# A change to a kernel

A Trainium2 kernel in raw Bass. Each change is traced through the code before it is run; then its result is given, and at the end why.

## The inputs

The reference program's inputs, by name, type and shape:

~~~text
x: float32 [4, 512, 512]
ctx_1024: float32 [4, 512, 256]
L0_xattn_in_proj_w: float32 [512, 256]
L0_xattn_conv_w: float32 [512, 4]
L0_xattn_conv_b: float32 [512]
L0_xattn_x_proj_w: float32 [48, 512]
L0_xattn_dt_proj_w: float32 [512, 16]
L0_xattn_dt_proj_b: float32 [512]
L0_xattn_A_log: float32 [512, 16]
L0_xattn_D: float32 [512]
L0_ffn_w_gate: float32 [2048, 512]
L0_ffn_w_up: float32 [2048, 512]
L0_ffn_w_down: float32 [512, 2048]
~~~

## The kernel

This version passes the check below. Parts that the changes do not touch are left out, as marked.

~~~python
from contextlib import ExitStack
import numpy as np
import concourse.bass as bass
from concourse import mybir
P = 128
BATCH, SEQ, DIM = 4, 512, 512
CTX = 256
CHAN = 512
NST = 16
TAPS = 4
RANK = 16
HID = 2048
EPS = 1e-5
L = 256
HALVES = SEQ // L
UNITS = BATCH * HALVES
ET = CHAN // P
# ... lines 18 to 45 stand in the diff
        wdt = sb("wdt", [RANK, CHAN])
        cw = sb("cw", [P, ET, TAPS])
        cb = sb("cb", [P, ET])
        dtb = sb("dtb", [P, ET])
        decay = sb("decay", [P, ET, NST])
        dhalf = sb("dhalf", [P, ET])
# ... lines 52 to 54 left out
        ctxs = sb("ctxs", [P, CT, L])
        xch = sb("xch", [P, ET, DIM])
        xin = sb("xin", [P, ET, TAPS - 1 + L])
        nohead = sb("nohead", [P, ET, TAPS - 1])
        u2 = sb("u2", [P, ET, L])
        tmp = sb("tmp", [P, ET, L])
        zs = sb("zs", [P, ET, L])
        xdbl = sb("xdbl", [RANK + 2 * NST, L])
        delta = [sb(f"delta{h}", [P, ET, L]) for h in range(2)]
        du = [sb(f"du{h}", [P, ET, L]) for h in range(2)]
# ... lines 65 to 77 stand in the diff
        zr = sb("zr", [P, ET])
        znb = sb("znb", [P, ET])
        yst = sb("yst", [P, TT, 6])
# ... lines 81 to 97 stand in the diff
        consts_made = sem("consts_made")
        decay_made = sem("decay_made")
        zeros_made = sem("zeros_made")
        proj_done = sem("proj_done")
        xdbl_done = sem("xdbl_done")
# ... lines 103 to 110 stand in the diff
        uth_ready = sem("uth_ready")
        xdbl_ready = sem("xdbl_ready")
        dt_read = sem("dt_read")
        soft_step = sem("soft_step")
        z_ready = sem("z_ready")
# ... lines 116 to 121 stand in the diff
        conv_started = sem("conv_started")
        conv_step = sem("conv_step")
# ... lines 124 to 137 stand in the diff
        yg_ready = sem("yg_ready")
# ... lines 139 to 144 stand in the diff
        block = stack.enter_context(nc.Block())
        def schedule(eng, unit):
            unit(0, 0, False)
            unit(0, 1, False)
            unit(1, 0, False)
            with eng.Fori(0, BATCH - 2) as i:
# ... lines 151 to 155 left out
        def parts(u, inside, jp):
            scans = inside or u < UNITS
            prepares = inside or u < UNITS - 1
            w, q = (u - 1, jp - LAG) if jp >= LAG else (u - 2, SLOTS - LAG + jp)
            feeds = inside or 0 <= w < UNITS
            return scans, prepares, (w, q) if feeds else None
        @block.sync
        def _(sp):
            def load_ctx(u):
                wait(sp, proj_done, 2 * u)
                sp.dma_start(ctxs[:], ctx_t[bass.ds(u, 1)].rearrange("o p c t -> (o p) c t")).then_inc(ctx_loaded, 16)
            def load_xch(b):
# ... lines 168 to 175 stand in the diff
                wait(sp, input_ready, NST * u + 2 * (jp - 1))
                wait(sp, scaled, NST * u + 2 * (jp - 1))
                src = bc_rows[bass.ds(u, 1), :, 2 * jp:2 * jp + 2, :].rearrange("o a n t -> o a (n t)")
                sp.dma_start(bc[jp % 2][:].rearrange("p a n t -> p a (n t)"),
                             src.broadcast_to([P, 2, 2 * L])).then_inc(bc_loaded[jp % 2], 16)
            def store_rows(u):
                sp.wait_ge(xdbl_ready, u + 1)
                sp.dma_start(bc_rows[bass.ds(u, 1)].rearrange("o a n t -> (o a n) t"),
                             xdbl[RANK:, :]).then_inc(rows_stored, 16)
# ... lines 185 to 203 stand in the diff
                    scans, prepares, ffn = parts(u, inside, jp)
                    if prepares and jp == 0:
                        load_ctx(u + 1)
                        if h == 1:
# ... lines 208 to 213 stand in the diff
                        if scans and (inside or u >= 2):
                            load_x2(u, h)
                    if prepares and jp == 4:
                        store_rows(u + 1)
                    if prepares and jp >= SLOTS - 2:
# ... lines 219 to 224 stand in the diff
        def _(pe):
# ... lines 226 to 232 stand in the diff
                                              win[:, c, et * P:(et + 1) * P], ctxs[:, c, :],
                                              start=(c == 0), stop=(c == CT - 1))
                    if et % 2 == 1:
                        mm.then_inc(proj_done, 1)
            def project_x(u):
                pe.wait_ge(u_ready, u + 1)
                pe.wait_ge(xin_ready, 2 * u + 1)
                for et in range(ET):
                    mm = nc.tensor.matmul(ps_misc[0][0:RANK + 2 * NST, 0:L], wx[:, et, :], u2[:, et, :],
                                          start=(et == 0), stop=(et == ET - 1))
                mm.then_inc(xdbl_done, 1)
            def project_dt(u):
                pe.wait_ge(xin_ready, 2 * u + 2)
                pe.wait_ge(xdbl_ready, u + 1)
                for et in range(ET):
                    mm = nc.tensor.matmul(ps_misc[1 - et // 2][:, (et % 2) * L:(et % 2 + 1) * L],
                                          wdt[:, et * P:(et + 1) * P], xdbl[0:RANK, :], start=True, stop=True)
                    if et % 2 == 1:
                        mm.then_inc(dt_done, 1)
# ... lines 252 to 258 stand in the diff
                                                 ident[:])
                    mm.then_inc(yt_done, 1)
            def transpose_norm(u, h):
                rows = gate[h][:].rearrange("p e t -> p (e t)").rearrange("p (t d) -> p t d", t=TT)
                for t in range(TT):
                    pe.wait_ge(xh_ready, 2 * u + t + 1)
                    for k in range(DT):
# ... lines 266 to 298 stand in the diff
            project_dt(0)
            pe.wait_ge(consts_made, 4)
            def unit(b, h, inside):
                u = HALVES * b + h
# ... lines 303 to 314 stand in the diff
                        project_in(u + 1)
                    if prepares and jp == 4:
                        project_x(u + 1)
                    if prepares and jp == 5:
                        project_dt(u + 1)
# ... lines 320 to 326 stand in the diff
                wait(act, conv_step, (TAPS - 1) * u)
                nc.scalar.activation(xin[:, :, 0:TAPS - 1], xin[:, :, L:L + TAPS - 1] if h else nohead[:],
                                     ACT.Copy).then_inc(head_ready, 1)
                act.wait_ge(head_ready, u + 1)
                for i in range(2):
                    act.wait_ge(proj_done, 2 * u + i + 1)
                    nc.scalar.activation(xin[:, 2 * i:2 * i + 2, TAPS - 1:],
                                         ps_misc[i][:].rearrange("p (e t) -> p e t", e=2), ACT.Copy).then_inc(xin_ready, 1)
            def start_conv(u):
                act.wait_ge(xin_ready, 2 * (u + 1))
                wait(act, xdbl_done, u)
                wait(act, du_ready, u)
                wait(act, acc_started, u)
                for et in range(ET):
                    a = nc.scalar.activation(u2[:, et, :], xin[:, et, 0:L], ACT.Identity, scale=cw[:, et, 0:1],
                                             bias=cb[:, et:et + 1])
                a.then_inc(conv_started, 1)
            def tanh_u(u):
                act.wait_ge(conv_step, (TAPS - 1) * (u + 1))
                wait(act, delta_ready, u)
                nc.scalar.activation(tmp[:], u2[:], ACT.Tanh, scale=0.5).then_inc(uth_ready, 1)
            def norm_z(u, h, b):
                act.wait_ge(znb_ready, b + 1)
                wait(act, zgate_ready, u)
                for et in range(ET):
                    a = nc.scalar.activation(zs[:, et, :], xch[:, et, h * L:(h + 1) * L], ACT.Identity,
                                             scale=zr[:, et:et + 1], bias=znb[:, et:et + 1])
                a.then_inc(z_ready, 1)
            def tanh_z(u):
                act.wait_ge(z_ready, u + 1)
                act.wait_ge(u_ready, u + 1)
                nc.scalar.activation(tmp[:], zs[:], ACT.Tanh, scale=0.5).then_inc(zth_ready, 1)
            def take_rows(u):
                act.wait_ge(xdbl_done, u + 1)
                wait(act, rows_stored, 16 * u)
                wait(act, dt_done, 2 * u)
                nc.scalar.activation(xdbl[:], ps_misc[0][0:RANK + 2 * NST, 0:L], ACT.Copy, scale=0.5).then_inc(xdbl_ready, 1)
            def soften(u, h):
                act.wait_ge(zgate_ready, u + 1)
                for et in range(ET):
                    if et % 2 == 0:
                        act.wait_ge(dt_done, 2 * u + et // 2 + 1)
                    src = ps_misc[1 - et // 2][:, (et % 2) * L:(et % 2 + 1) * L]
                    nc.scalar.activation(delta[h][:, et, :], src, ACT.Relu, bias=dtb[:, et:et + 1])
                    a = nc.scalar.activation(tmp[:, et, :], src, ACT.Abs, bias=dtb[:, et:et + 1])
                    if et % 2 == 1:
                        a.then_inc(dt_read, 1)
                act.wait_ge(dt_read, 2 * (u + 1))
                nc.scalar.activation(tmp[:], tmp[:], ACT.Exp, scale=-1.0).then_inc(soft_step, 1)
                act.wait_ge(soft_step, 2 * u + 1)
                nc.scalar.activation(tmp[:], tmp[:], ACT.Ln, bias=1.0).then_inc(soft_step, 1)
            def start_acc(u, h):
                act.wait_ge(u_ready, u + 1)
                wait(act, yg_ready, u - 1)
                for et in range(ET):
                    a = nc.scalar.activation(acc[h][:, et, :], u2[:, et, :], ACT.Copy, scale=dhalf[:, et:et + 1])
                a.then_inc(acc_started, 1)
# ... lines 384 to 399 stand in the diff
                rows = gate[h][:].rearrange("p e t -> p (e t)").rearrange("p (t d) -> p t d", t=TT)
                for t in range(TT):
# ... lines 402 to 411 stand in the diff
            act.wait_ge(decay_made, 1)
            nc.scalar.activation(decay[:], decay[:], ACT.Copy, scale=-1.0).then_inc(decay_made, 1)
            nc.scalar.activation(dhalf[:], dhalf[:], ACT.Copy, scale=0.5).then_inc(decay_made, 1)
            act.wait_ge(zeros_made, 3)
            act.wait_ge(decay_made, 3)
# ... lines 417 to 436 stand in the diff
                        decays(u + 1, 1 - h, 0)
                    if jp == 0 and (inside or 0 < u <= UNITS):
                        norm_y(u - 1, 1 - h)
                    if jp == LAG - 1 and (inside or 0 < u <= UNITS):
                        take_norm(u - 1)
                    if prepares:
# ... lines 443 to 457 left out
        def _(pool):
            def rstd_z(b):
                pool.wait_ge(stats_step, 2 * (b + 1))
                wait(pool, z_ready, HALVES * b)
                nc.gpsimd.tensor_tensor(zr[:], zmv[:, :, 1], epsilon[:], ALU.add).then_inc(rstd_step, 1)
                pool.wait_ge(rstd_step, 2 * b + 1)
                nc.gpsimd.tensor_tensor(zr[:], zr[:], neghalf[:], ALU.pow).then_inc(rstd_step, 1)
            def rstd_y(u):
                pool.wait_ge(ystats_step, 2 * (u + 1))
                wait(pool, xh_ready, 2 * u)
# ... lines 468 to 482 stand in the diff
            pool.wait_ge(consts_made, 3)
            pool.affine_select(out=ident[:], in_=ident[:], compare_op=ALU.not_equal, fill=1.0, base=0,
# ... lines 485 to 490 stand in the diff
                    scans, prepares, ffn = parts(u, inside, jp)
                    if jp == 0 and (inside or 0 < u <= UNITS):
# ... lines 493 to 500 stand in the diff
        @block.vector
        def _(dve):
            def stats_z(b):
                dve.wait_ge(xch_loaded, 16 * (b + 1))
                wait(dve, znb_ready, b)
                for et in range(ET):
                    i = nc.vector.bn_stats(zst[:, et, :], xch[:, et, :])
# ... lines 508 to 510 left out
                for et in range(ET):
                    i = nc.vector.bn_aggr(zmv[:, et, :], zst[:, et, :])
                i.then_inc(stats_step, 1)
            def shift_z(b):
                dve.wait_ge(rstd_step, 2 * (b + 1))
                nc.vector.scalar_tensor_tensor(znb[:], zmv[:, :, 0], -1.0, zr[:], ALU.mult, ALU.mult).then_inc(znb_ready, 1)
            def convolve(u, taps):
                for tap in taps:
# ... lines 519 to 522 left out
                    for et in range(ET):
                        i = nc.vector.scalar_tensor_tensor(u2[:, et, :], xin[:, et, tap:tap + L], cw[:, et, tap:tap + 1],
                                                           u2[:, et, :], ALU.mult, ALU.add)
                    i.then_inc(conv_step, 1)
            def silu_u(u):
                dve.wait_ge(uth_ready, u + 1)
                nc.vector.scalar_tensor_tensor(u2[:], tmp[:], 1.0, u2[:], ALU.add, ALU.mult).then_inc(u_ready, 1)
            def silu_z(u, h):
                dve.wait_ge(zth_ready, u + 1)
                wait(dve, xht_done, 2 * (u - 1))
                nc.vector.scalar_tensor_tensor(gate[h][:], tmp[:], 1.0, zs[:], ALU.add, ALU.mult).then_inc(zgate_ready, 1)
            def step_u(u, h):
                dve.wait_ge(soft_step, 2 * (u + 1))
# ... lines 536 to 578 stand in the diff
                for t in range(TT):
                    dve.wait_ge(x2_ready, 2 * u + t + 1)
                    i = nc.vector.bn_stats(yst[:, t, :], x2[h][:, t, :])
                i.then_inc(ystats_step, 1)
                dve.wait_ge(ystats_step, 2 * u + 1)
                wait(dve, ynb_ready, u)
                nc.vector.memset(waiter[:], 0.0)
                for t in range(TT):
                    i = nc.vector.bn_aggr(ymv[:, t, :], yst[:, t, :])
                i.then_inc(ystats_step, 1)
# ... lines 589 to 611 stand in the diff
            convolve(0, range(1, TAPS))
# ... lines 613 to 659 stand in the diff
def program(nc, shapes):
    ins = [nc.dram_tensor(f"in_{name}", shape, F32, kind="ExternalInput").ap() for name, shape in shapes]
    out = nc.dram_tensor("out_0", (BATCH, SEQ, DIM), F32, kind="ExternalOutput").ap()
    build(nc, *ins, out)
def kernel(x, ctx_1024, L0_xattn_in_proj_w, L0_xattn_conv_w, L0_xattn_conv_b, L0_xattn_x_proj_w, L0_xattn_dt_proj_w,
           L0_xattn_dt_proj_b, L0_xattn_A_log, L0_xattn_D, L0_ffn_w_gate, L0_ffn_w_up, L0_ffn_w_down):
    import concourse.bacc as bacc
    from concourse.bass_utils import run_bass_kernel_spmd
    def tiled(a):
# ... lines 669 to 674 stand in the diff
        "w_in": tiled(np.asarray(L0_xattn_in_proj_w).T),
        "conv_w": tiled(L0_xattn_conv_w),
        "conv_b": tiled(L0_xattn_conv_b),
        "w_x": tiled(np.asarray(L0_xattn_x_proj_w).T),
        "w_dt": np.asarray(L0_xattn_dt_proj_w).T,
# ... lines 680 to 687 stand in the diff
    nc = bacc.Bacc("TRN2", target_bir_lowering=False, num_devices=1, dynamic_dma_scratch_size=2048)
    program(nc, [(name, a.shape) for name, a in arrays.items()])
    r = run_bass_kernel_spmd(nc, [{f"in_{name}": a for name, a in arrays.items()}], core_ids=[0])
    return np.asarray(r.results[0]["out_0"])
~~~

## The check

Each version is built for the chip and then run in the instruction-level simulator with its race detector on. The run must end, and the outputs must be finite and agree with the reference within bounds. A version can fail by a data race, a semaphore race, a deadlock, NaN or inf, wrong values, a read of memory that it has not written, or a refusal by the build. The simulator fills memory that was never written with NaN and refuses most reads of bytes that still belong to an earlier tile. The race detector takes semaphore waits and drains, with what follows from them, as order. Queue order serves between TensorE's matmuls and transposes, except in the row-tile case below; on another engine it does not order a compute instruction's write after an earlier compute instruction's read, whatever the distance. It also counts as data races, when nothing orders them, two engines on one PSUM bank and 32-partition quadrant, reads included; two matmuls from different row tiles of one tiling mode into one bank and quadrant; and two Pool instructions in which different Q7 cores both read or both write the same 16 partitions, the cores being counted from each operand's start partition. A wait on an engine's compute instruction covers its earlier compute instructions. Most reads of SBUF or PSUM bytes last written under another tensor's name are refused, padding included.

## Change 1, to the kernel above

~~~diff
--- before.py
+++ after.py
@@ -18,28 +18,32 @@
 CT = CTX // P
 DT = DIM // P
 TT = L // P
+HT = HID // P
 SLOTS = 8
 LAG = 2
 XBUF = 4
-PAD = L + 1
+GU = 2 * DT * P
+EARLY = 8
 F32 = mybir.dt.float32
+F32R = mybir.dt.float32r
 ALU = mybir.AluOpType
 ACT = mybir.ActivationFunctionType
 def wait(eng, sem, count):
     if not isinstance(count, int) or count > 0:
         eng.wait_ge(sem, count)
-def build(nc, ctx_t, x, w_in, conv_w, conv_b, w_x, w_dt, dt_b, a_log, d_skip, w_gate, w_up, w_down, out):
+def build(nc, ctx_t, x, w_in, conv_w, conv_b, w_x, w_dt, dt_b, a_log, d_skip, w_gu, w_down, out):
     x_chan = x.rearrange("b (e p) t -> b p e t", p=P)
     x_tok = x.rearrange("b (h t p) d -> (b h) p t d", p=P, t=TT)
     out_tok = out.rearrange("b (h t p) d -> (b h) p t d", p=P, t=TT)
+    low_parts = nc.dram_tensor("low_parts", (HT, P, GU), F32, kind="Internal").ap()
     bc_rows = nc.dram_tensor("bc_rows", (UNITS, 2, NST, L), F32, kind="Internal").ap()
     with ExitStack() as stack:
-        def sb(name, shape):
-            return stack.enter_context(nc.sbuf_tensor(name, shape, F32))
+        def sb(name, shape, dtype=F32):
+            return stack.enter_context(nc.sbuf_tensor(name, shape, dtype))
         def sem(name):
             return stack.enter_context(nc.semaphore(name))
-        wg = sb("wg", [P, DT, HID])
-        wu = sb("wu", [P, DT, HID])
+        whigh = sb("whigh", [P, HT, GU], F32R)
+        wlow = [sb(f"wlow{i}", [P, GU], F32R) for i in range(2)]
         wd = sb("wd", [P, HID // P, DIM])
         win = sb("win", [P, CT, CHAN])
         wx = sb("wx", [P, ET, RANK + 2 * NST])
@@ -65,13 +69,16 @@
         gate = [sb(f"gate{h}", [P, ET, L]) for h in range(2)]
         acc = [sb(f"acc{h}", [P, ET, L]) for h in range(2)]
         x2 = [sb(f"x2{h}", [P, TT, DIM]) for h in range(2)]
-        da = [sb(f"da{i}", [P, ET, PAD]) for i in range(2)]
-        st = [sb(f"st{i}", [P, ET, PAD]) for i in range(XBUF)]
-        carry = sb("carry", [P, NST, ET])
+        st = [sb(f"st{i}", [P, ET, L]) for i in range(XBUF)]
+        pair = sb("pair", [P, ET, L])
+        carry = sb("carry", [P, ET, NST])
+        first = sb("first", [P, ET, NST])
+        passed = sb("passed", [P, ET, NST])
         bc = [sb(f"bc{i}", [P, 2, 2, L]) for i in range(2)]
-        xht = sb("xht", [P, DT, L])
-        th = [sb(f"th{i}", [P, 2 * L]) for i in range(2)]
-        gu = [sb(f"gu{i}", [P, 2 * L]) for i in range(2)]
+        xhigh = sb("xhigh", [P, DT, L], F32R)
+        xlow = sb("xlow", [P, DT, L], F32R)
+        th = [sb(f"th{i}", [P, L]) for i in range(2)]
+        gu = [sb(f"gu{i}", [P, L]) for i in range(2)]
         waiter = sb("waiter", [P, 1])
         zst = sb("zst", [P, ET, 6])
         zmv = sb("zmv", [P, ET, 2])
@@ -81,17 +88,20 @@
         ymv = sb("ymv", [P, TT, 2])
         yr = sb("yr", [P, TT])
         ynb = sb("ynb", [P, TT])
-        ps_gate = [stack.enter_context(nc.psum_tensor(f"ps_gate{i}", [P, 2 * L], F32)) for i in range(2)]
-        ps_up = [stack.enter_context(nc.psum_tensor(f"ps_up{i}", [P, 2 * L], F32)) for i in range(2)]
+        ps_gu = [stack.enter_context(nc.psum_tensor(f"ps_gu{i}", [P, 2 * L], F32)) for i in range(2)]
+        ps_da = [stack.enter_context(nc.psum_tensor(f"ps_da{i}", [P, 2, L], F32)) for i in range(2)]
         ps_down = [stack.enter_context(nc.psum_tensor(f"ps_down{i}", [P, DIM], F32)) for i in range(TT)]
         ps_misc = [stack.enter_context(nc.psum_tensor(f"ps_misc{i}", [P, 2 * L], F32)) for i in range(2)]
         small_loaded = sem("small_loaded")
-        wg_loaded = sem("wg_loaded")
-        wu_loaded = sem("wu_loaded")
+        raw_loaded = [sem(f"raw_loaded{i}") for i in range(2)]
+        high_made = sem("high_made")
+        low_made = sem("low_made")
+        low_stored = [sem(f"low_stored{i}") for i in range(2)]
+        wlow_loaded = [sem(f"wlow_loaded{i}") for i in range(2)]
         wd_loaded = sem("wd_loaded")
         ctx_loaded = sem("ctx_loaded")
         xch_loaded = sem("xch_loaded")
-        x2_loaded = sem("x2_loaded")
+        x2_loaded = [sem(f"x2_loaded{h}") for h in range(2)]
         rows_stored = sem("rows_stored")
         bc_loaded = [sem(f"bc_loaded{i}") for i in range(2)]
         out_stored = sem("out_stored")
@@ -103,8 +113,7 @@
         dt_done = sem("dt_done")
         yt_done = sem("yt_done")
         xht_done = sem("xht_done")
-        gate_done = sem("gate_done")
-        up_done = sem("up_done")
+        gateup_done = sem("gateup_done")
         down_done = sem("down_done")
         xin_ready = sem("xin_ready")
         head_ready = sem("head_ready")
@@ -116,6 +125,7 @@
         zth_ready = sem("zth_ready")
         acc_started = sem("acc_started")
         decays_ready = sem("decays_ready")
+        first_ready = sem("first_ready")
         xh_ready = sem("xh_ready")
         xht_ready = sem("xht_ready")
         tanh_ready = sem("tanh_ready")
@@ -124,14 +134,17 @@
         rstd_step = sem("rstd_step")
         yrstd_step = sem("yrstd_step")
         scaled = sem("scaled")
+        paired = sem("paired")
         u_ready = sem("u_ready")
         delta_ready = sem("delta_ready")
         du_ready = sem("du_ready")
         stats_step = sem("stats_step")
         znb_ready = sem("znb_ready")
         zgate_ready = sem("zgate_ready")
+        first_made = sem("first_made")
+        passed_on = sem("passed_on")
+        input_ready = sem("input_ready")
         seeded = sem("seeded")
-        input_ready = sem("input_ready")
         scanned = sem("scanned")
         saved = sem("saved")
         added = sem("added")
@@ -139,6 +152,7 @@
         x2_ready = sem("x2_ready")
         ystats_step = sem("ystats_step")
         ynb_ready = sem("ynb_ready")
+        xlow_ready = sem("xlow_ready")
         silu_ready = sem("silu_ready")
         gu_ready = sem("gu_ready")
         out_ready = sem("out_ready")
@@ -168,8 +182,10 @@
                 wait(sp, z_ready, HALVES * b)
                 sp.dma_start(xch[:], x_chan[bass.ds(b, 1)].rearrange("o p e t -> (o p) e t")).then_inc(xch_loaded, 16)
             def load_x2(u, h):
+                if isinstance(u, int) and u < 2:
+                    sp.wait_ge(low_made, HT)
                 wait(sp, out_stored, 16 * (u - 1))
-                sp.dma_start(x2[h][:], x_tok[bass.ds(u, 1)].rearrange("o p t d -> (o p) t d")).then_inc(x2_loaded, 16)
+                sp.dma_start(x2[h][:], x_tok[bass.ds(u, 1)].rearrange("o p t d -> (o p) t d")).then_inc(x2_loaded[h], 16)
             def load_bc(u, jp):
                 if jp == 0:
                     sp.wait_ge(rows_stored, 16 * (u + 1))
@@ -185,19 +201,24 @@
             def store_out(w, h):
                 sp.wait_ge(out_ready, 2 * (w + 1))
                 sp.dma_start(out_tok[bass.ds(w, 1)].rearrange("o p t d -> (o p) t d"), x2[h][:]).then_inc(out_stored, 16)
+            def load_raw(tile):
+                wait(sp, low_made, tile - 1)
+                sp.dma_start(x2[tile % 2][:].rearrange("p t d -> p (t d)"), w_gu[tile]).then_inc(raw_loaded[tile % 2], 16)
+            def store_low(tile):
+                sp.wait_ge(low_made, tile + 1)
+                sp.dma_start(low_parts[tile], wlow[tile % 2][:].bitcast(F32)).then_inc(low_stored[tile % 2], 16)
             load_ctx(0)
             for dst, src in ((win, w_in), (cw, conv_w), (cb, conv_b), (dtb, dt_b), (decay, a_log), (dhalf, d_skip),
                              (wx, w_x), (wdt, w_dt)):
                 sp.dma_start(dst[:], src).then_inc(small_loaded, 16)
             load_xch(0)
+            for tile in range(EARLY):
+                load_raw(tile)
+                if tile >= 2:
+                    store_low(tile - 2)
             store_rows(0)
             load_bc(0, 0)
             load_bc(0, 1)
-            load_x2(0, 0)
-            load_x2(1, 1)
-            sp.dma_start(wg[:], w_gate).then_inc(wg_loaded, 16)
-            sp.dma_start(wu[:], w_up).then_inc(wu_loaded, 16)
-            sp.dma_start(wd[:], w_down).then_inc(wd_loaded, 16)
             def unit(b, h, inside):
                 u = HALVES * b + h
                 for jp in range(SLOTS):
@@ -208,6 +229,22 @@
                             load_xch(b + 1)
                     if scans and jp < SLOTS - 2:
                         load_bc(u, jp + 2)
+                    if not inside and u == 0:
+                        share = (HT - EARLY) // SLOTS
+                        for tile in range(EARLY + jp * share, EARLY + (jp + 1) * share):
+                            load_raw(tile)
+                            store_low(tile - 2)
+                        some = slice(jp * HT // SLOTS, (jp + 1) * HT // SLOTS)
+                        sp.dma_start(wd[:, some, :], w_down[:, some, :]).then_inc(wd_loaded, 16)
+                        if jp == SLOTS - 1:
+                            store_low(HT - 2)
+                            store_low(HT - 1)
+                            load_x2(0, 0)
+                            load_x2(1, 1)
+                            for i in range(2):
+                                sp.wait_ge(low_stored[0], 16 * HT // 2)
+                                sp.wait_ge(low_stored[1], 16 * HT // 2)
+                                sp.dma_start(wlow[i][:].bitcast(F32), low_parts[i]).then_inc(wlow_loaded[i], 16)
                     if ffn and ffn[1] == 1:
                         if inside or u >= 2:
                             store_out(u - 2, h)
@@ -219,6 +256,8 @@
                         load_bc(u + 1, jp - (SLOTS - 2))
             schedule(sp, unit)
             store_out(UNITS - 1, (UNITS - 1) % 2)
+            for i in range(2):
+                sp.wait_ge(low_stored[i], 16 * HT // 2)
             sp.wait_ge(rows_stored, 16 * UNITS)
             sp.wait_ge(out_stored, 16 * UNITS)
         @block.tensor
@@ -226,7 +265,7 @@
             def project_in(u):
                 pe.wait_ge(ctx_loaded, 16 * (u + 1))
                 wait(pe, dt_read, 2 * u)
-                wait(pe, xht_ready, 2 * (u - 1))
+                wait(pe, xlow_ready, 2 * (u - 1))
                 for et in range(ET):
                     for c in range(CT):
                         mm = nc.tensor.matmul(ps_misc[et // 2][:, (et % 2) * L:(et % 2 + 1) * L],
@@ -252,7 +291,7 @@
             def transpose_y(u, h, prepared):
                 pe.wait_ge(yg_ready, u + 1)
                 pe.wait_ge(dt_read, 2 * (u + 2) if prepared else 2 * (u + 1))
-                wait(pe, xht_ready, 2 * u)
+                wait(pe, xlow_ready, 2 * u)
                 for t in range(TT):
                     for et in range(ET):
                         mm = nc.tensor.transpose(ps_misc[t][:, et * P:(et + 1) * P], gate[h][:, et, t * P:(t + 1) * P],
@@ -266,33 +305,34 @@
                         mm = nc.tensor.transpose(ps_misc[t][:, k * P:(k + 1) * P], rows[:, t, k * P:(k + 1) * P],
                                                  ident[:])
                     mm.then_inc(xht_done, 1)
-            def down(w, q):
-                p = SLOTS * w + q
-                pe.wait_ge(gu_ready, p + 1)
-                if q == 0:
+            def down(w, tile):
+                g = HT * w + tile
+                pe.wait_ge(gu_ready, g + 1)
+                if tile == 0:
                     wait(pe, out_ready, 2 * w)
                 for t in range(TT):
-                    for j in range(2):
-                        mm = nc.tensor.matmul(ps_down[t][:], gu[q % 2][:, j * L + t * P:j * L + (t + 1) * P],
-                                              wd[:, 2 * q + j, :], start=(q == 0 and j == 0),
-                                              stop=(q == SLOTS - 1 and j == 1))
+                    mm = nc.tensor.matmul(ps_down[t][:], gu[tile % 2][:, t * P:(t + 1) * P], wd[:, tile, :],
+                                          start=(tile == 0), stop=(tile == HT - 1))
                 mm.then_inc(down_done, 1)
-            def feed(w, q, first):
-                p = SLOTS * w + q
-                if q == 0:
-                    if not first:
-                        down(w - 1, SLOTS - 1)
-                    pe.wait_ge(xht_ready, 2 * (w + 1))
-                for ps, weights, free, done in ((ps_gate, wg, silu_ready, gate_done), (ps_up, wu, gu_ready, up_done)):
-                    wait(pe, free, p - 1)
-                    for j in range(2):
-                        tile = 2 * q + j
-                        for k in range(DT):
-                            mm = nc.tensor.matmul(ps[q % 2][:, j * L:(j + 1) * L], weights[:, k, tile * P:(tile + 1) * P],
-                                                  xht[:, k, :], start=(k == 0), stop=(k == DT - 1))
-                    mm.then_inc(done, 1)
-                if q > 0:
-                    down(w, q - 1)
+            def feed(w, tile, begins):
+                g = HT * w + tile
+                if tile == 0:
+                    if not begins:
+                        down(w - 1, HT - 1)
+                    pe.wait_ge(xlow_ready, 2 * (w + 1))
+                wait(pe, gu_ready, g - 1)
+                pe.wait_ge(wlow_loaded[tile % 2], 16 * (HT // 2 * w + tile // 2 + 1))
+                for i in range(2):
+                    for k in range(DT):
+                        cols = slice((i * DT + k) * P, (i * DT + k + 1) * P)
+                        products = ((whigh[:, tile, cols], xhigh), (whigh[:, tile, cols], xlow),
+                                    (wlow[tile % 2][:, cols], xhigh))
+                        for m, (weights, rows) in enumerate(products):
+                            mm = nc.tensor.matmul(ps_gu[tile % 2][:, i * L:(i + 1) * L], weights, rows[:, k, :],
+                                                  start=(k == 0 and m == 0), stop=(k == DT - 1 and m == 2))
+                mm.then_inc(gateup_done, 1)
+                if tile > 0:
+                    down(w, tile - 1)
             pe.wait_ge(small_loaded, 16 * 8)
             project_in(0)
             project_x(0)
@@ -303,12 +343,13 @@
                 for jp in range(SLOTS):
                     scans, prepares, ffn = parts(u, inside, jp)
                     if ffn:
-                        first = not inside and ffn[0] == 0
-                        if first and ffn[1] == 0:
-                            pe.wait_ge(wg_loaded, 16)
-                            pe.wait_ge(wu_loaded, 16)
-                            pe.wait_ge(wd_loaded, 16)
-                        feed(ffn[0], ffn[1], first)
+                        w, q = ffn
+                        begins = not inside and w == 0
+                        if begins and q == 0:
+                            pe.wait_ge(high_made, HT)
+                            pe.wait_ge(wd_loaded, 16 * SLOTS)
+                        feed(w, 2 * q, begins)
+                        feed(w, 2 * q + 1, begins)
                     if jp == LAG - 1 and (inside or 0 < u <= UNITS):
                         transpose_norm(u - 1, 1 - h)
                     if prepares and jp == 2:
@@ -320,7 +361,7 @@
                 if scans:
                     transpose_y(u, h, prepares)
             schedule(pe, unit)
-            down(UNITS - 1, SLOTS - 1)
+            down(UNITS - 1, HT - 1)
         @block.scalar
         def _(act):
             def take_in(u, h):
@@ -384,16 +425,27 @@
             def decays(u, h, n):
                 if n == 0:
                     act.wait_ge(delta_ready, u + 1)
-                wait(act, scanned, NST * u + n - 1)
-                for et in range(ET):
-                    a = nc.scalar.activation(da[n % 2][:, et, 1:], delta[h][:, et, :], ACT.Exp,
-                                             scale=decay[:, et, n:n + 1])
-                a.then_inc(decays_ready, 1)
-            def tanh_gate(w, q):
-                p = SLOTS * w + q
-                act.wait_ge(gate_done, p + 1)
-                wait(act, gu_ready, p - 1)
-                nc.scalar.activation(th[q % 2][:], ps_gate[q % 2][:], ACT.Tanh, scale=0.5).then_inc(tanh_ready, 1)
+                for i in range(2):
+                    wait(act, scanned, 2 * (NST * u + n - 1) + i + 1)
+                    for e in range(2):
+                        et = 2 * i + e
+                        a = nc.scalar.activation(ps_da[i][:, e, 1:], delta[h][:, et, 1:], ACT.Exp,
+                                                 scale=decay[:, et, n:n + 1])
+                    a.then_inc(decays_ready, 1)
+            def first_decays(b):
+                act.wait_ge(first_made, b + 1)
+                nc.scalar.activation(first[:], first[:], ACT.Exp).then_inc(first_ready, 1)
+            def split_high(tile):
+                act.wait_ge(raw_loaded[tile % 2], 16 * (tile // 2 + 1))
+                nc.scalar.activation(whigh[:, tile, :], x2[tile % 2][:].rearrange("p t d -> p (t d)"), ACT.Copy
+                                     ).then_inc(high_made, 1)
+            def tanh_gate(w, tile, more):
+                g = HT * w + tile
+                act.wait_ge(gateup_done, g + 1)
+                if more:
+                    act.dma_start(wlow[tile % 2][:].bitcast(F32), low_parts[(tile + 2) % HT]).then_inc(wlow_loaded[tile % 2], 16)
+                wait(act, gu_ready, g - 1)
+                nc.scalar.activation(th[tile % 2][:], ps_gu[tile % 2][:, 0:L], ACT.Tanh, scale=0.5).then_inc(tanh_ready, 1)
             def norm_y(u, h):
                 act.wait_ge(ynb_ready, u + 1)
                 act.wait_ge(yt_done, 2 * (u + 1))
@@ -402,10 +454,10 @@
                     nc.scalar.activation(rows[:, t, :], x2[h][:, t, :], ACT.Identity, scale=yr[:, t:t + 1],
                                          bias=ynb[:, t:t + 1]).then_inc(xh_ready, 1)
             def take_norm(u):
-                wait(act, up_done, SLOTS * u)
+                wait(act, gateup_done, HT * u)
                 for t in range(TT):
                     act.wait_ge(xht_done, 2 * u + t + 1)
-                    nc.scalar.activation(xht[:, :, t * P:(t + 1) * P],
+                    nc.scalar.activation(xhigh[:, :, t * P:(t + 1) * P],
                                          ps_misc[t][:].rearrange("p (k l) -> p k l", k=DT), ACT.Copy).then_inc(xht_ready, 1)
             act.wait_ge(small_loaded, 16 * 8)
             nc.scalar.activation(decay[:], decay[:], ACT.Exp).then_inc(decay_made, 1)
@@ -417,20 +469,37 @@
             take_in(0, 0)
             start_conv(0)
             norm_z(0, 0, 0)
+            split_high(0)
+            split_high(1)
             tanh_u(0)
+            split_high(2)
             tanh_z(0)
+            split_high(3)
             take_rows(0)
+            split_high(4)
             soften(0, 0)
+            split_high(5)
             start_acc(0, 0)
             decays(0, 0, 0)
+            split_high(6)
+            split_high(7)
             def unit(b, h, inside):
                 u = HALVES * b + h
                 for jp in range(SLOTS):
                     scans, prepares, ffn = parts(u, inside, jp)
+                    if ffn:
+                        w, q = ffn
+                        tanh_gate(w, 2 * q, inside or w < UNITS - 1 or q < SLOTS - 1)
                     if scans:
                         decays(u, h, 2 * jp + 1)
+                    if not inside and u == 0:
+                        share = (HT - EARLY) // SLOTS
+                        for tile in range(EARLY + jp * share, EARLY + (jp + 1) * share):
+                            split_high(tile)
                     if ffn:
-                        tanh_gate(*ffn)
+                        tanh_gate(w, 2 * q + 1, inside or w < UNITS - 1 or q < SLOTS - 1)
+                    if prepares and h == 0 and jp == SLOTS - 1:
+                        first_decays(b)
                     if scans and jp < SLOTS - 1:
                         decays(u, h, 2 * jp + 2)
                     elif prepares and jp == SLOTS - 1:
@@ -468,15 +537,26 @@
                 nc.gpsimd.tensor_tensor(yr[:], ymv[:, :, 1], epsilon[:, 0:TT], ALU.add).then_inc(yrstd_step, 1)
                 pool.wait_ge(yrstd_step, 2 * u + 1)
                 nc.gpsimd.tensor_tensor(yr[:], yr[:], neghalf[:, 0:TT], ALU.pow).then_inc(yrstd_step, 1)
+            def split_low(tile):
+                pool.wait_ge(raw_loaded[tile % 2], 16 * (tile // 2 + 1))
+                pool.wait_ge(high_made, tile + 1)
+                wait(pool, low_stored[tile % 2], 16 * (tile // 2))
+                nc.gpsimd.tensor_tensor(wlow[tile % 2][:], x2[tile % 2][:].rearrange("p t d -> p (t d)"),
+                                        whigh[:, tile, :].bitcast(F32), ALU.subtract).then_inc(low_made, 1)
             def scale(u, h, b, n):
                 if n % 2 == 0:
                     pool.wait_ge(bc_loaded[n // 2 % 2], 16 * (SLOTS // 2 * u + n // 4 + 1))
-                pool.wait_ge(scanned, NST * u + n + 1)
+                pool.wait_ge(scanned, 2 * (NST * u + n + 1))
                 if h == 0:
                     pool.wait_ge(saved, NST * b + n + 1)
-                s = st[n % XBUF][:, :, 1:]
-                nc.gpsimd.tensor_tensor(s, s, bc[n // 2 % 2][:, 1, n % 2:n % 2 + 1, :].broadcast_to([P, ET, L]),
+                s = st[n % XBUF]
+                nc.gpsimd.tensor_tensor(s[:], s[:], bc[n // 2 % 2][:, 1, n % 2:n % 2 + 1, :].broadcast_to([P, ET, L]),
                                         ALU.mult).then_inc(scaled, 1)
+            def add_pair(u, jp):
+                pool.wait_ge(scaled, NST * u + 2 * jp + 2)
+                wait(pool, added, SLOTS * u + jp)
+                nc.gpsimd.tensor_tensor(pair[:], st[2 * jp % XBUF][:], st[(2 * jp + 1) % XBUF][:], ALU.add
+                                        ).then_inc(paired, 1)
             pool.memset(neghalf[:], -0.5).then_inc(consts_made, 1)
             pool.memset(epsilon[:], EPS).then_inc(consts_made, 1)
             pool.memset(ident[:], 0.0).then_inc(consts_made, 1)
@@ -485,6 +565,8 @@
                                pattern=[[-1, P]], channel_multiplier=1).then_inc(consts_made, 1)
             pool.wait_ge(small_loaded, 16 * 8)
             rstd_z(0)
+            for tile in range(EARLY):
+                split_low(tile)
             def unit(b, h, inside):
                 u = HALVES * b + h
                 for jp in range(SLOTS):
@@ -493,8 +575,12 @@
                         rstd_y(u - 1)
                     if scans:
                         scale(u, h, b, 2 * jp)
-                    if scans:
                         scale(u, h, b, 2 * jp + 1)
+                        add_pair(u, jp)
+                    if not inside and u == 0:
+                        share = (HT - EARLY) // SLOTS
+                        for tile in range(EARLY + jp * share, EARLY + (jp + 1) * share):
+                            split_low(tile)
                     if prepares and jp == 2 and h == 1:
                         rstd_z(b + 1)
             schedule(pool, unit)
@@ -536,43 +622,52 @@
                 nc.vector.tensor_tensor(delta[h][:], delta[h][:], tmp[:], ALU.add).then_inc(delta_ready, 1)
                 dve.wait_ge(delta_ready, u + 1)
                 nc.vector.scalar_tensor_tensor(du[h][:], delta[h][:], 0.5, u2[:], ALU.mult, ALU.mult).then_inc(du_ready, 1)
-            def feed_state(u, h, n):
+            def make_first(b):
+                for et in range(ET):
+                    i = nc.vector.tensor_scalar(first[:, et, :], decay[:, et, :], delta[1][:, et, 0:1], None, ALU.mult)
+                i.then_inc(first_made, 1)
+            def pass_on(b):
+                dve.wait_ge(first_ready, b + 1)
+                dve.wait_ge(saved, NST * (b + 1))
+                nc.vector.tensor_tensor(passed[:], carry[:], first[:], ALU.mult).then_inc(passed_on, 1)
+            def feed_state(u, h, b, n):
                 s = st[n % XBUF]
-                wait(dve, added, NST * u + n - XBUF + 1)
-                if h == 0:
-                    nc.vector.memset(s[:, :, 0], 0.0).then_inc(seeded, 1)
-                else:
-                    nc.vector.tensor_copy(s[:, :, 0], carry[:, n, :]).then_inc(seeded, 1)
                 if n == 0:
                     dve.wait_ge(du_ready, u + 1)
                 if n % 2 == 0:
                     dve.wait_ge(bc_loaded[n // 2 % 2], 16 * (SLOTS // 2 * u + n // 4 + 1))
-                nc.vector.tensor_tensor(s[:, :, 1:], du[h][:],
-                                        bc[n // 2 % 2][:, 0, n % 2:n % 2 + 1, :].broadcast_to([P, ET, L]),
+                    wait(dve, paired, SLOTS * u + n // 2 - 1)
+                nc.vector.tensor_tensor(s[:], du[h][:], bc[n // 2 % 2][:, 0, n % 2:n % 2 + 1, :].broadcast_to([P, ET, L]),
                                         ALU.mult).then_inc(input_ready, 1)
+            def seed(u, b, n):
+                s = st[n % XBUF]
+                dve.wait_ge(input_ready, NST * u + n + 1)
+                dve.wait_ge(passed_on, b + 1)
+                nc.vector.tensor_tensor(s[:, :, 0], s[:, :, 0], passed[:, :, n], ALU.add).then_inc(seeded, 1)
             def scan(u, h, b, n):
-                s = st[n % XBUF]
-                flat = s[:].rearrange("p e t -> p (e t)")
-                dve.wait_ge(decays_ready, NST * u + n + 1)
-                dve.wait_ge(seeded, NST * u + n + 1)
                 dve.wait_ge(input_ready, NST * u + n + 1)
-                nc.vector.tensor_tensor_scan(flat, da[n % 2][:].rearrange("p e t -> p (e t)"), flat, 0.0,
-                                             ALU.mult, ALU.add).then_inc(scanned, 1)
-                if h == 0:
-                    dve.wait_ge(scanned, NST * u + n + 1)
-                    nc.vector.tensor_copy(carry[:, n, :], s[:, :, L]).then_inc(saved, 1)
-            def add(u, h, n):
-                if n == 0:
+                if h == 1:
+                    dve.wait_ge(seeded, NST * b + n + 1)
+                for i in range(2):
+                    flat = st[n % XBUF][:, 2 * i:2 * i + 2, :].rearrange("p e t -> p (e t)")
+                    dve.wait_ge(decays_ready, 2 * (NST * u + n) + i + 1)
+                    nc.vector.tensor_tensor_scan(flat, ps_da[i][:].rearrange("p e t -> p (e t)"), flat, 0.0,
+                                                 ALU.mult, ALU.add).then_inc(scanned, 1)
+            def save(u, b, n):
+                dve.wait_ge(scanned, 2 * (NST * u + n + 1))
+                nc.vector.tensor_copy(carry[:, :, n], st[n % XBUF][:, :, L - 1]).then_inc(saved, 1)
+            def add(u, h, jp):
+                if jp == 0:
                     dve.wait_ge(acc_started, u + 1)
-                dve.wait_ge(scaled, NST * u + n + 1)
-                wait(dve, added, NST * u + n)
-                nc.vector.tensor_tensor(acc[h][:], acc[h][:], st[n % XBUF][:, :, 1:], ALU.add).then_inc(added, 1)
+                dve.wait_ge(paired, SLOTS * u + jp + 1)
+                wait(dve, added, SLOTS * u + jp)
+                nc.vector.tensor_tensor(acc[h][:], acc[h][:], pair[:], ALU.add).then_inc(added, 1)
             def gate_y(u, h):
-                dve.wait_ge(added, NST * (u + 1))
+                dve.wait_ge(added, SLOTS * (u + 1))
                 dve.wait_ge(zgate_ready, u + 1)
                 nc.vector.scalar_tensor_tensor(gate[h][:], acc[h][:], 0.5, gate[h][:], ALU.mult, ALU.mult).then_inc(yg_ready, 1)
-            def add_y(u, h):
-                dve.wait_ge(x2_loaded, 16 * (u + 1))
+            def add_y(u, h, b):
+                dve.wait_ge(x2_loaded[h], 16 * (b + 1))
                 for t in range(TT):
                     dve.wait_ge(yt_done, 2 * u + t + 1)
                     nc.vector.tensor_tensor(x2[h][:, t, :], ps_misc[t][:], x2[h][:, t, :], ALU.add).then_inc(x2_ready, 1)
@@ -589,23 +684,32 @@
             def shift_y(u):
                 dve.wait_ge(yrstd_step, 2 * (u + 1))
                 nc.vector.scalar_tensor_tensor(ynb[:], ymv[:, :, 0], -1.0, yr[:], ALU.mult, ALU.mult).then_inc(ynb_ready, 1)
-            def swiglu(w, q):
-                p = SLOTS * w + q
-                dve.wait_ge(tanh_ready, p + 1)
-                nc.vector.scalar_tensor_tensor(th[q % 2][:], th[q % 2][:], 1.0, ps_gate[q % 2][:], ALU.add, ALU.mult
-                                               ).then_inc(silu_ready, 1)
-                dve.wait_ge(silu_ready, p + 1)
-                dve.wait_ge(up_done, p + 1)
-                wait(dve, down_done, p - 1)
-                nc.vector.tensor_tensor(gu[q % 2][:], th[q % 2][:], ps_up[q % 2][:], ALU.mult).then_inc(gu_ready, 1)
+            def take_low(u):
+                for t in range(TT):
+                    dve.wait_ge(xht_ready, 2 * u + t + 1)
+                    nc.vector.tensor_tensor(xlow[:, :, t * P:(t + 1) * P],
+                                            ps_misc[t][:].rearrange("p (k l) -> p k l", k=DT),
+                                            xhigh[:, :, t * P:(t + 1) * P].bitcast(F32), ALU.subtract
+                                            ).then_inc(xlow_ready, 1)
+            def silu_gate(w, tile):
+                g = HT * w + tile
+                dve.wait_ge(tanh_ready, g + 1)
+                nc.vector.scalar_tensor_tensor(th[tile % 2][:], th[tile % 2][:], 1.0, ps_gu[tile % 2][:, 0:L],
+                                               ALU.add, ALU.mult).then_inc(silu_ready, 1)
+            def times_up(w, tile):
+                g = HT * w + tile
+                dve.wait_ge(silu_ready, g + 1)
+                wait(dve, down_done, g - 1)
+                nc.vector.tensor_tensor(gu[tile % 2][:], th[tile % 2][:], ps_gu[tile % 2][:, L:2 * L], ALU.mult
+                                        ).then_inc(gu_ready, 1)
             def finish(w, h):
-                dve.wait_ge(down_done, SLOTS * (w + 1))
+                dve.wait_ge(down_done, HT * (w + 1))
                 for t in range(TT):
                     nc.vector.scalar_tensor_tensor(x2[h][:, t, :], ps_down[t][:], 0.5, x2[h][:, t, :], ALU.mult, ALU.add
                                                    ).then_inc(out_ready, 1)
             nc.vector.memset(nohead[:], 0.0).then_inc(zeros_made, 1)
-            for buffer in da:
-                nc.vector.memset(buffer[:, :, 0], 0.0).then_inc(zeros_made, 1)
+            for bank in ps_da:
+                nc.vector.memset(bank[:, :, 0], 0.0).then_inc(zeros_made, 1)
             stats_z(0)
             shift_z(0)
             dve.wait_ge(small_loaded, 16 * 8)
@@ -613,47 +717,55 @@
             silu_u(0)
             silu_z(0, 0)
             step_u(0, 0)
-            feed_state(0, 0, 0)
             def unit(b, h, inside):
                 u = HALVES * b + h
                 for jp in range(SLOTS):
                     scans, prepares, ffn = parts(u, inside, jp)
+                    if jp == 0 and h == 1 and scans:
+                        pass_on(b)
                     for n in (2 * jp, 2 * jp + 1):
                         if scans:
-                            if n < NST - 1:
-                                feed_state(u, h, n + 1)
+                            feed_state(u, h, b, n)
+                        if ffn:
+                            w, tile = ffn[0], 2 * ffn[1] + n % 2
+                            silu_gate(w, tile)
+                        if scans and h == 1:
+                            seed(u, b, n)
+                        if ffn:
+                            times_up(w, tile)
+                        if n == 4 and (inside or u >= 2) and ffn:
+                            finish(u - 2, h)
+                        if n == 0 and (inside or 0 < u <= UNITS):
+                            add_y(u - 1, 1 - h, b if h else b - 1)
+                        if scans:
                             scan(u, h, b, n)
-                            if n >= 2:
-                                add(u, h, n - 2)
-                        if n == 0 and (inside or 0 < u <= UNITS):
-                            add_y(u - 1, 1 - h)
                         if n == 1 and (inside or 0 < u <= UNITS):
                             shift_y(u - 1)
+                        if n == 2 * LAG - 1 and (inside or 0 < u <= UNITS):
+                            take_low(u - 1)
                         if prepares and n == 6:
                             convolve(u + 1, [1])
                         if prepares and n == 7:
                             convolve(u + 1, [2, 3])
                         if prepares and n == 8:
                             silu_u(u + 1)
-                    if prepares and h == 1:
-                        if jp == 1:
+                        if scans and h == 0:
+                            save(u, b, n)
+                    if scans and jp > 0:
+                        add(u, h, jp - 1)
+                    if prepares:
+                        if jp == 1 and h == 1:
                             stats_z(b + 1)
-                        if jp == 2:
+                        if jp == 2 and h == 1:
                             shift_z(b + 1)
-                    if ffn:
-                        swiglu(*ffn)
-                        if ffn[1] == 0 and (inside or u >= 2):
-                            finish(u - 2, h)
-                    if prepares:
                         if jp == 4:
                             silu_z(u + 1, 1 - h)
                         if jp == 6:
                             step_u(u + 1, 1 - h)
+                            if h == 0:
+                                make_first(b)
                 if scans:
-                    add(u, h, NST - 2)
-                    if prepares:
-                        feed_state(u + 1, 1 - h, 0)
-                    add(u, h, NST - 1)
+                    add(u, h, SLOTS - 1)
                     gate_y(u, h)
             schedule(dve, unit)
             finish(UNITS - 1, (UNITS - 1) % 2)
@@ -669,6 +781,7 @@
         a = np.asarray(a)
         return a.reshape(-1, P, *a.shape[1:]).swapaxes(0, 1)
     ctx = np.asarray(ctx_1024).reshape(UNITS, L, CT, P).transpose(0, 3, 2, 1)
+    gate_up = np.stack([np.asarray(L0_ffn_w_gate), np.asarray(L0_ffn_w_up)]).reshape(2, HT, P, DT, P)
     arrays = {
         "ctx": ctx,
         "x": np.asarray(x),
@@ -680,8 +793,7 @@
         "dt_b": tiled(L0_xattn_dt_proj_b),
         "a_log": tiled(L0_xattn_A_log),
         "d_skip": tiled(L0_xattn_D),
-        "w_gate": tiled(np.asarray(L0_ffn_w_gate).T),
-        "w_up": tiled(np.asarray(L0_ffn_w_up).T),
+        "w_gu": gate_up.transpose(1, 4, 0, 3, 2).reshape(HT, P, GU),
         "w_down": tiled(np.asarray(L0_ffn_w_down).T),
     }
     arrays = {name: np.ascontiguousarray(a) for name, a in arrays.items()}
~~~

### Trace

1. Inventory, in diff order.
 - Constants and inputs: w_gate and w_up merge into w_gu; DRAM `low_parts` is added.
 - SBUF: wg/wu become whigh plus wlow[2]. The da buffers go. st loses its pad column. pair, first, passed and xlow are added; th and gu halve.
 - PSUM: ps_gate/ps_up become ps_gu[2] and ps_da[2].
 - Semaphores: raw_loaded, low_stored, wlow_loaded and x2_loaded are per parity; high_made, low_made, first_*, passed_on, paired, xlow_ready and gateup_done are added.
 - SP: load_raw, store_low, spread wd loads. PE: three-product feed per tile. ACT: decays into PSUM, split_high, wlow reload by DMA. Pool: split_low, add_pair. DVE: seed, save, pair adds, take_low; the order inside a unit changes.
 - Host: w_gu layout.

2. Space. PSUM: ps_gu, ps_da, ps_down and ps_misc are two tensors of 2048 bytes each, eight banks in all. SBUF bytes per partition: whigh 65536, wlow 8192, wd 32768, win 4096, wx 768, wdt 2048, small constants 368, ctxs 2048, xch 8192, xin 4144, nohead 48, u2/tmp/zs 12288, xdbl 1024, delta/du/gate/acc/x2 40960, st 16384, pair 4096, carry/first/passed 768, bc 8192, xhigh/xlow 8192, th/gu 4096, statistics about 244. That is 224452. Lines 52–54 are left out (ident and two constants, by use about 544), so near 224996. The Trainium skill's SBUF page gives 224 KiB (229376) less the DMA scratch, here set to 2048: 227328. It fits with about 2.3 KB left, apart from padding.

3. Operands. The scan takes ps_da from PSUM and st from SBUF; silu_gate, times_up and take_low each have one PSUM input. The PSUM page's limit of one PSUM tensor input per VectorE instruction is kept. Pool's new operands (x2, whigh, wlow, st, pair) are all SBUF. F32R tiles that DMAs touch are bitcast to F32, so no DMA casts. The direct producers of whigh, wlow, xhigh and xlow write F32R; the wlow reload carries bytes that were stored from F32R.

4. ps_da: can ACT overwrite or collide with a scan? `wait(act, scanned, 2 * (NST * u + n - 1) + i + 1)`: at u=0, n=1, i=0 the count is 1, the first scan on bank 0; i=1 needs 2. At u=1, n=0, i=0 it is 31, the i=0 scan of n=15. DVE waits `2 * (NST * u + n) + i + 1`, so each bank alternates. Column 0 is zeroed under zeros_made (1+2=3), and ACT waits for 3.

5. Arithmetic of the scan. Decay 0 at column 0 of each et row resets the state, so s[:,e,0] alone starts it. For h=1, seed adds carry·exp(decay·delta[0]). make_first reads delta[1] after step_u, whose own wait covers it; ACT exponentiates after first_made; pass_on waits first_ready and `saved` 16(b+1). Rewriting `first` for b+1 follows DVE's passed_on wait in seed. Rewriting `passed` follows the seeded waits in scan. Rewriting carry follows passed_on too.

6. st ring of four. feed_state at even n waits `paired` 8u+n/2−1: at u=0, n=4 that is 1 (n=0,1 consumed); at u=1, n=0 it is 7 and at n=2 it is 8. save's read is covered because scale waits `saved` and add_pair waits `scaled`. pair is rewritten only after `added` 8u+jp, and add reads only after `paired` 8u+jp+1. DVE reaches add(jp−1) at the end of jp, while feed at jp needs only pair jp−2, so no cycle arises.

7. Weight splitting. load_raw(7) waits low_made 6, hence split_high(5), which follows soften(0,0). Does soften need store_rows, which SP has not yet issued? take_rows(0) has no rows_stored wait, so it does not. split_low(7) needs low_stored[1]=48: stores 1, 3, 5, all in the prologue. In unit 0, jp=0, SP passes load_bc(0,2) (input_ready 2, scaled 2), then load_raw(8) and store_low(6). Pool finishes scale(0), scale(1) and add_pair before split_low(8), and ACT finishes decays(1) before split_high(8). At jp=7, split_low(15) needs low_stored[1]=112, stores 1 to 13, and store_low(13) is issued before store_low(15)'s wait. The first wlow loads wait for 128 on both parities.

8. wlow reuse. ACT issues tile g+2 after `gateup_done` g+1; PE had waited for g's load, so one DMA per parity is in flight. The count 16*(8w+tile//2+1) steps by 16. `more` is false only for w=7, tiles 14 and 15. x2[h] gets real rows after low_made 16, and x2_loaded[h] counts b+1, matching `b if h else b - 1`.

9. FFN banks. feed(g) waits gu_ready g−1, so tile g−2 is fully read. ACT's tanh read precedes silu_gate through tanh_ready. Both halves of ps_gu use separate columns, and the first group has ended when the second sets start. down(w,0) waits out_ready 2w; finish(w−1) needs down_done 16w, whose last down is issued at feed(w,0), before feed(w,1). No cycle. The layout (HT, dim p, gate/up, k, hidden) matches `cols`.

10. ps_misc. take_low reads after ACT through xht_ready; project_in(u+1) waits xlow_ready 2u and transpose_y(u) also 2u, covering unit u−1. take_low at n=3 follows scan(3), which decays(4) needs before take_norm on ACT. That closes.

11. Tighter ACT/DVE coupling. decays(n) formerly needed scan n−2 and now needs n−1. DVE's convolve at n=6 needs start_conv, and silu_u at n=8 needs tanh_u. If ACT called start_conv only at jp=3, it would sit behind decays(8), which needs scan(7), behind convolve([1]): a cycle. tanh_u at jp=4 would cycle likewise. Those ACT lines, 443–457, are left out. Calls at jp=2 and jp=3 are safe: decays(6) needs scan(5), and decays(8) needs scan(7), ahead of convolve([2,3]). PE's project_in at jp=2 is compatible with that, but the printed lines do not decide it.

12. Remaining order. project_x at PE jp=4 follows down of the tile whose times_up comes at n=8, before silu_u. soften by jp=6 needs at most scan(13), before step_u at the end of jp=6. first_decays at jp=7 follows make_first at jp=6.

13. Forecast. No printed line yields a fault. The riskiest new access is ACT writing ps_da beside DVE's scans, closed by the per-bank `scanned` wait. Remaining doubt lies in the unseen ACT slots of step 11 (a deadlock), the float32r rules and the narrow space. A pass is expected.

Verdict before the run: it passes the check (chance of passing: 71 in 100).

### Result

The version passed the check.

## Why change 1 passed

A near version failed with a semaphore race:

~~~text
SemaphoreRace: DVE (I-6641) waits for semaphore $112 x2_loaded >= 16, which can be met by SP (I-164) (incremented it to 16) and also by SP (I-166) (incremented it to 32): on hardware the wait may pass after either.
~~~

From that version to this one:

~~~diff
--- before.py
+++ after.py
@@ -102,5 +102,5 @@
         ctx_loaded = sem("ctx_loaded")
         xch_loaded = sem("xch_loaded")
-        x2_loaded = sem("x2_loaded")
+        x2_loaded = [sem(f"x2_loaded{h}") for h in range(2)]
         rows_stored = sem("rows_stored")
         bc_loaded = [sem(f"bc_loaded{i}") for i in range(2)]
@@ -186,5 +186,5 @@
                     sp.wait_ge(low_made, HT)
                 wait(sp, out_stored, 16 * (u - 1))
-                sp.dma_start(x2[h][:], x_tok[bass.ds(u, 1)].rearrange("o p t d -> (o p) t d")).then_inc(x2_loaded, 16)
+                sp.dma_start(x2[h][:], x_tok[bass.ds(u, 1)].rearrange("o p t d -> (o p) t d")).then_inc(x2_loaded[h], 16)
             def load_bc(u, jp):
                 if jp == 0:
@@ -667,6 +667,6 @@
                 dve.wait_ge(zgate_ready, u + 1)
                 nc.vector.scalar_tensor_tensor(gate[h][:], acc[h][:], 0.5, gate[h][:], ALU.mult, ALU.mult).then_inc(yg_ready, 1)
-            def add_y(u, h):
-                dve.wait_ge(x2_loaded, 16 * (u + 1))
+            def add_y(u, h, b):
+                dve.wait_ge(x2_loaded[h], 16 * (b + 1))
                 for t in range(TT):
                     dve.wait_ge(yt_done, 2 * u + t + 1)
@@ -737,5 +737,5 @@
                             finish(u - 2, h)
                         if n == 0 and (inside or 0 < u <= UNITS):
-                            add_y(u - 1, 1 - h)
+                            add_y(u - 1, 1 - h, b if h else b - 1)
                         if scans:
                             scan(u, h, b, n)
~~~

Change 1 moves `load_x2(0, 0)` and `load_x2(1, 1)` to the last slot of unit 0, back to back. For u = 0 and 1, `wait(sp, out_stored, 16 * (u - 1))` adds nothing, so both transfers are in flight together.

With one semaphore, as in the near version, `x2_loaded >= 16` could be met by either load. The message says this: met by SP I-164 (to 16) and by I-166 (to 32), likely these two loads. The line that prevents it is `.then_inc(x2_loaded[h], 16)`, with `dve.wait_ge(x2_loaded[h], 16 * (b + 1))`. The argument `b if h else b - 1` gives unit 0 and unit 1 each the count 16 on their own semaphore. Later loads wait for the store of unit u−2, so increments on one parity are ordered after the earlier wait.

The Trainium skill's DMA page states the rule: one semaphore per in-flight slot, since two transfers sharing one can fill the count between them.

The passing kernel also shared the semaphore. There the loads stood in the prologue, before `load_bc(0, 2)`, whose arrival DVE awaits long before `add_y(0)`. That arrival likely orders the increments of the two earlier loads too, which would explain the pass. The DMA page says completion is not FIFO per issuing engine, so that is no guarantee where the later DMA runs on fewer engines.

The trace in hindsight. The forecast was right. Step 8 decided it most nearly: it matched `x2_loaded[h]` with `b + 1` and with `b if h else b - 1`, and that recounts correctly, but it did not say why a shared semaphore would fail with both first loads in flight.

Step 2's total, 224452 bytes plus about 544, recounts, and the build shows that it fits. Step 11 rested on left-out ACT lines: the pass settles that the unseen `start_conv` and `tanh_u` slots do not deadlock. The float32r operands named as a doubt in step 13 were accepted too. The pass settles these for the build and the simulator only.

To carry over. When a change moves two loads that share one completion semaphore, check whether both can be in flight at the first wait; if so, and that wait does not count both, it may pass after either, and giving each buffer its own semaphore, with its wait counted per buffer, is one cure.
